# A change to a kernel

A Trainium2 kernel in raw Bass. Each change is traced through the code before it is run; then its result is given, and at the end why.

## The inputs

From the reference program:

~~~python
kernel_name = 'mk_seq_postln_d2_jaxref_r8_9a7290'
~~~

The reference program's inputs, by name, type and shape:

~~~text
L0_attn_hidden_states: float32 [8, 512, 128]
L0_attn_Wq: float32 [128, 1024]
L0_attn_Wk: float32 [128, 1024]
L0_attn_Wv: float32 [128, 1024]
L0_attn_Wo: float32 [1024, 128]
L0_attn_rel_bias_table: float32 [32, 16]
L0_ffn_gate_W: float32 [128, 8]
L0_ffn_gate_b: float32 [8]
L0_ffn_W1: float32 [8, 128, 256]
L0_ffn_b1: float32 [8, 256]
L0_ffn_W2: float32 [8, 256, 128]
L0_ffn_b2: float32 [8, 128]
L0_ffn_ln_gamma: float32 [128]
L0_ffn_ln_beta: float32 [128]
L1_attn_qkv_w: float32 [128, 384]
L1_attn_qkv_b: float32 [384]
L1_attn_qn_scale: float32 [8]
L1_attn_qn_bias: float32 [8]
L1_attn_kn_scale: float32 [8]
L1_attn_kn_bias: float32 [8]
L1_attn_ttt_gate: float32 [128, 512]
L1_attn_ttt_val: float32 [128, 512]
L1_attn_ttt_proj: float32 [512, 128]
L1_attn_proj_w: float32 [128, 128]
L1_attn_proj_b: float32 [128]
L1_ffn_norm_weight: float32 [128]
L1_ffn_router_weight: float32 [16, 128]
L1_ffn_router_bias: float32 [16]
L1_ffn_fc1_weight: float32 [16, 512, 128]
L1_ffn_fc1_bias: float32 [16, 512]
L1_ffn_fc2_weight: float32 [16, 128, 512]
L1_ffn_fc2_bias: float32 [16, 128]
~~~

## The kernel

This version passes the check below. Parts that the changes do not touch are left out, as marked.

~~~python
from contextlib import ExitStack
import math
import numpy as np
import concourse.bass as bass
from concourse import mybir
from concourse.alu_op_type import AluOpType as ALU
F32 = mybir.dt.float32
F32R = mybir.dt.float32r
BF16 = mybir.dt.bfloat16
I32 = mybir.dt.int32
U32 = mybir.dt.uint32
ACT = mybir.ActivationFunctionType
AX = mybir.AxisListType
P = 128
D = 128
BATCH, SEQ = 8, 512
N_TOK = BATCH * SEQ
TILES = N_TOK // P
CHUNKS = N_TOK // 512
HEADS, D_KV = 16, 64
BUCKETS, MAX_DIST = 32, 128
# ... lines 22 to 32 left out
class Core:
# ... lines 34 to 37 left out
    def sem(self, name):
        self.n += 1
        self.semaphores.append(self.nc.alloc_semaphore(f"{name}_{self.n}"))
        return self.semaphores[-1]
# ... lines 42 to 45 left out
    def sb(self, stack, name, shape, dt=F32):
        self.n += 1
        return stack.enter_context(self.nc.sbuf_tensor(f"{name}_{self.n}", shape, dt))
    def ps(self, stack, name, shape, dt=F32):
        self.n += 1
        return stack.enter_context(self.nc.psum_tensor(f"{name}_{self.n}", shape, dt))
def prepare(core, ins, keep):
    nc = core.nc
    x, ident = keep["x"], keep["ident"]
# ... lines 55 to 58 left out
    with ExitStack() as st:
        whole = [core.sb(st, n, [P, HEADS * D_KV]) for n in ("wq", "wk", "wv")]
        onehot = core.sb(st, "onehot", [BUCKETS, 2 * SEQ])
        table = core.sb(st, "table", [BUCKETS, HEADS])
# ... lines 63 to 66 left out
        w_in = [core.sem(f"w_in{i}") for i in range(3)]
        block = st.enter_context(nc.Block())
# ... lines 69 to 79 left out
        def _(pool):
            pool.memset(ident[:, :], 0.0).then_inc(zeroed, 1)
            pool.wait_ge(zeroed, 1)
            pool.affine_select(out=ident[:, :], in_=ident[:, :], compare_op=ALU.not_equal, fill=1.0,
                               base=0, pattern=[[-1, P]], channel_multiplier=1)
        @block.tensor
        def _(pe):
            pe.wait_ge(b_in, 32)
            for c in range(2):
                mm = pe.matmul(line_ps[c][:, :], table[:, :], onehot[:, c * SEQ:(c + 1) * SEQ], start=True, stop=True)
            mm.then_inc(line_done, 1)
        @block.scalar
        def _(act):
            act.wait_ge(line_done, 1)
            for c in range(2):
                act.copy(line[:, c * SEQ:(c + 1) * SEQ], line_ps[c][:, :]).then_inc(line_copied, 1)
            for i in range(3):
                act.wait_ge(w_in[i], 16)
                act.activation(parts[i][0][:, :], whole[i][:, :], ACT.Copy, scale=scales[i]).then_inc(w_hi_ready, 1)
        @block.vector
        def _(dve):
            for i in range(3):
                dve.wait_ge(w_hi_ready, i + 1)
                dve.scalar_tensor_tensor(parts[i][1][:, :], whole[i][:, :], scales[i], parts[i][0][:, :].bitcast(F32), ALU.mult, ALU.subtract)
BIAS_W = SEQ + (SEQ // P - 1) * P
def transpose_tokens(core, src, dst, ident):
    nc = core.nc
    with ExitStack() as st:
        bank = [core.ps(st, f"tt{i}", [P, 4, P]) for i in range(4)]
        turn_done, by_act, by_dve = core.sem("tt_done"), core.sem("tt_by_act"), core.sem("tt_by_dve")
        block = st.enter_context(nc.Block())
        @block.tensor
        def _(pe):
            for c in range(CHUNKS):
                if c >= 4:
                    pe.wait_ge(by_act if c % 2 == 0 else by_dve, (c - 4) // 2 + 1)
                for j in range(4):
                    mm = pe.transpose(bank[c % 4][:, j, :], src[:, 4 * c + j, :], ident[:, :])
                mm.then_inc(turn_done, 1)
        @block.scalar
        def _(act):
            for c in range(0, CHUNKS, 2):
                act.wait_ge(turn_done, c + 1)
                act.copy(dst[:, c * 512:(c + 1) * 512], bank[c % 4][:, :, :].rearrange("p a b -> p (a b)")).then_inc(by_act, 1)
        @block.vector
        def _(dve):
            for c in range(1, CHUNKS, 2):
                dve.wait_ge(turn_done, c + 1)
                dve.tensor_copy(dst[:, c * 512:(c + 1) * 512], bank[c % 4][:, :, :].rearrange("p a b -> p (a b)")).then_inc(by_dve, 1)
def transpose_parts(core, src, parts, ident):
    nc = core.nc
    hi, lo = parts
    with ExitStack() as st:
        bank = [core.ps(st, f"tp{i}", [P, 4, P]) for i in range(4)]
        turn_done, hi_ready, lo_ready = core.sem("tp_done"), core.sem("tp_hi"), core.sem("tp_lo")
        block = st.enter_context(nc.Block())
        @block.tensor
        def _(pe):
            for c in range(CHUNKS):
                if c >= 4:
                    pe.wait_ge(lo_ready, c - 3)
                for j in range(4):
                    mm = pe.transpose(bank[c % 4][:, j, :], src[:, 4 * c + j, :], ident[:, :])
                mm.then_inc(turn_done, 1)
        @block.scalar
        def _(act):
            for c in range(CHUNKS):
                act.wait_ge(turn_done, c + 1)
                act.copy(hi[:, c * 512:(c + 1) * 512], flat(bank[c % 4][:, :, :])).then_inc(hi_ready, 1)
        @block.vector
        def _(dve):
            for c in range(CHUNKS):
                dve.wait_ge(hi_ready, c + 1)
                dve.tensor_tensor(lo[:, c * 512:(c + 1) * 512], flat(bank[c % 4][:, :, :]), hi[:, c * 512:(c + 1) * 512].bitcast(F32),
                                  ALU.subtract).then_inc(lo_ready, 1)
PASSES = ((0, 0), (0, 1), (1, 0))
def attention(core, ins, keep):
    nc = core.nc
    x, ident, wo, bias = (keep[k] for k in ("x", "ident", "wo", "bias"))
# ... lines 159 to 161 left out
    PAIRS = HEADS // 2
    STEPS = PAIRS * BATCH
# ... lines 164 to 166 left out
    with ExitStack() as st:
# ... lines 168 to 177 left out
        bank = lambda name: core.ps(st, name, [P, SEQ])
# ... lines 179 to 184 left out
        exp_done = [core.sem(f"exp_done{a}") for a in range(2)]
        bias_in, wo_in = [core.sem(f"bias_in{i}") for i in range(HEADS // 2)], core.sem("wo_in")
        block = st.enter_context(nc.Block())
# ... lines 188 to 194 left out
        def _(sp):
            for h in range(HEADS):
                src = bass.AP(bias_line.tensor, h * 2 * SEQ, [[1, P], [1, BIAS_W]])
                sp.dma_start(bias[:, h, :], src).then_inc(bias_in[h // 2], 16)
                if h in (2, 3):
                    half = slice((h - 2) * D_KV, (h - 1) * D_KV)
                    sp.dma_start(wo[half, :, :], ins["L0_attn_Wo"].rearrange("(h p) d -> p h d", p=D_KV)).then_inc(wo_in, 16)
# ... lines 202 to 473 left out
class Norms:
    GROUPS, G = 4, TILES // 4
    def __init__(self, core, st, scales=1):
# ... lines 477 to 484 left out
    def of(self, g):
# ... lines 486 to 489 left out
    def moments(self, dve, g, k):
        of, raw = self.of(g), self.raw
        if k == 0:
            dve.wait_ge(self.seen, self.G * (g + 1))
            dve.tensor_tensor(self.sums[:, of], raw[:, of, 1], raw[:, of, 4], ALU.add).then_inc(self.summed, 1)
        elif k == 1:
            dve.tensor_tensor(self.apart[:, of], raw[:, of, 1], raw[:, of, 4], ALU.subtract).then_inc(self.parted, 1)
        elif k == 2:
            dve.tensor_tensor(self.spread[:, of], raw[:, of, 2], raw[:, of, 5], ALU.add).then_inc(self.pooled, 1)
        elif k == 3:
            dve.wait_ge(self.parted, g + 1)
            dve.scalar_tensor_tensor(self.square[:, of], self.apart[:, of], 0.25, self.apart[:, of], ALU.mult, ALU.mult).then_inc(self.squared, 1)
        elif k == 4:
            dve.wait_ge(self.pooled, g + 1)
            dve.wait_ge(self.squared, g + 1)
            dve.scalar_tensor_tensor(self.var[:, of], self.spread[:, of], 1.0 / D, self.square[:, of], ALU.mult, ALU.add).then_inc(self.var_ready, 1)
        elif k == 6:
            dve.wait_ge(self.rooted, g + 1)
            dve.reciprocal(self.inv[:, :, of], self.std[:, :, of]).then_inc(self.inv_ready, 1)
        elif k == 7:
            dve.wait_ge(self.summed, g + 1)
            dve.wait_ge(self.inv_ready, g + 1)
            dve.scalar_tensor_tensor(self.shift[:, of], self.sums[:, of], -0.5, self.inv[:, 0, of], ALU.mult, ALU.mult).then_inc(self.shift_ready, 1)
# ... lines 513 to 515 left out
    def root(self, act, g):
        act.wait_ge(self.var_ready, g + 1)
        act.activation(self.std[:, 0, self.of(g)], self.var[:, self.of(g)], ACT.Sqrt, bias=self.eps[:, 0:1]).then_inc(self.rooted, 1)
    def apply(self, act, x, t):
        return act.activation(x[:, t, :], x[:, t, :], ACT.Identity, bias=self.shift[:, t:t + 1], scale=self.inv[:, 0, t:t + 1])
def steps(eng, step, total, lag, peel, period=2):
    for n in range(peel):
        step(n, n % period)
    with eng.Fori(peel // period, total // period) as i:
        for p in range(period):
            step(period * i + p, p)
    for n in range(total, total + lag):
        step(n, n % period)
# ... lines 529 to 543 stand in the diff
        @block.gpsimd
# ... lines 545 to 554 stand in the diff
            def then(instruction):
                done[0] += 1
                instruction.then_inc(did, 1)
                dve.wait_ge(did, done[0])
            then(dve.tensor_tensor(w[:, :, :], logit_ps[:, :, :], along(gb), ALU.add))
            then(dve.tensor_reduce(m[:, :], w[:, :, :], AX.X, ALU.max))
            then(dve.tensor_tensor(w[:, :, :], w[:, :, :], over(m[:, :]), ALU.subtract))
            dve.wait_ge(exp_done, 1)
# ... lines 563 to 565 left out
            dve.wait_ge(rank_ready, 1)
            for i in range(2):
                then(dve.tensor_reduce(top[:, i, :], w[:, :, :], AX.X, ALU.max))
                then(dve.tensor_tensor(t[:, :, :], w[:, :, :], over(top[:, i, :]), ALU.is_equal))
                then(dve.tensor_tensor(t[:, :, :], t[:, :, :], along(rank), ALU.mult))
                then(dve.tensor_reduce(m[:, :], t[:, :, :], AX.X, ALU.max))
# ... lines 572 to 580 stand in the diff
    R, K = 2, SLOT_TILES
    with ExitStack() as st:
        ones, before = core.sb(st, "ones", [P, P]), core.sb(st, "before", [P, P])
        lane, tile_no = core.sb(st, "lane", [P, P]), core.sb(st, "tile_no", [P, K])
        token_tile, token_line, pair = core.sb(st, "token_tile", [P, TILES]), core.sb(st, "token_line", [P, 1]), core.sb(st, "pair", [P, TILES, 2])
        carry_t, carry_e = core.sb(st, "carry_t", [P, R * E_0, TILES]), core.sb(st, "carry_e", [P, R, E_0])
        total, run, slot = (core.sb(st, n, [P, R * E_0, TILES]) for n in ("total", "run", "slot"))
        groups_i, groups, upto, base = core.sb(st, "groups_i", [P, R, E_0], I32), *(core.sb(st, n, [P, R, E_0]) for n in ("groups", "upto", "base"))
        owned, owner = core.sb(st, "owned", [P, R, K, E_0]), core.sb(st, "owner", [P, R, K])
        place, place_i = core.sb(st, "place", [P, R, TILES]), core.sb(st, "place_i", [P, R, TILES], I32)
        digit_i, low, high = core.sb(st, "digit_i", [P, 2, R, TILES], I32), core.sb(st, "low", [P, R, TILES]), core.sb(st, "high", [P, R, TILES])
# ... lines 592 to 599 left out
        ones_ready, const_ready, counted, did, low_ready, sq_ready, in_lane_ready, what_ready, looked_up, paired, pair_out = (core.sem(n) for n in names)
        block = st.enter_context(nc.Block())
        CONSTS = 8
        @block.sync
        def _(sp):
            sp.wait_ge(paired, 2)
            sp.dma_start(keep["x_rows"].rearrange("(t p) d -> p t d", p=P)[:, :, D:], pair[:, :, :]).then_inc(pair_out, 16)
            sp.wait_ge(pair_out, 16)
# ... lines 608 to 623 left out
        def _(pe):
# ... lines 625 to 627 left out
            pe.matmul(total_ps[:, :, :, :].rearrange("p i t e -> p (i t e)"), ones[:, :],
                      hot[:, :, :, :].rearrange("p i t e -> p (i t e)"), start=True, stop=True).then_inc(counted, 1)
# ... lines 630 to 648 left out
        def _(dve):
            n = 0
            def then(instruction):
                nonlocal n
                n += 1
                instruction.then_inc(did, 1)
                dve.wait_ge(did, n)
# ... lines 656 to 680 left out
            for i in range(R):
                then(dve.tensor_tensor(in_tile[i][:, :, :], over(high[:, i, :]), tile_no[:, :].unsqueeze(1).to_broadcast([P, TILES, K]), ALU.is_equal))
                if i == 0:
                    dve.tensor_tensor(what[0][:, :, 0, :], in_tile[0][:, :, :], over(token_tile[:, :]), ALU.mult).then_inc(what_ready, 1)
                    dve.tensor_scalar(what[0][:, :, 1, :], in_tile[0][:, :, :], token_line[:, 0:1], None, ALU.mult).then_inc(what_ready, 1)
                    dve.tensor_tensor(in_lane[0][:, :, :], low[:, 0, :].unsqueeze(2).to_broadcast([P, TILES, P]),
                                      lane[:, :].unsqueeze(1).to_broadcast([P, TILES, P]), ALU.is_equal).then_inc(in_lane_ready, 1)
# ... lines 688 to 690 left out
            for i in range(R):
                then(dve.tensor_tensor(owned[:, i, :, :], upto[:, i, :].unsqueeze(1).to_broadcast([P, K, E_0]),
                                       tile_no[:, :].unsqueeze(2).to_broadcast([P, K, E_0]), ALU.is_le))
            then(dve.tensor_reduce(owner[:, :, :], owned[:, :, :, :], AX.X, ALU.add))
            then(dve.tensor_scalar(expert[:, :, :], owner[:, :, :], float(E_0 - 1), None, ALU.min))
            then(dve.tensor_copy(home[:, :], place[:, 1, :]))
            for i in range(R):
                dve.wait_ge(looked_up, i + 1)
                then(dve.tensor_copy(line[i][:, :], back_ps[i][:, 1, :]))
# ... lines 700 to 841 stand in the diff
    GROUPS, G = 4, TILES // 4
    with ExitStack() as st:
        f = core.sb(st, "f", [P, TILES, D])
# ... lines 845 to 847 left out
        did, finished = core.sem("fdid"), core.sem("finished")
# ... lines 849 to 851 left out
        block = st.enter_context(nc.Block())
# ... lines 853 to 856 left out
        def _(pool):
            for t in range(TILES):
                pool.indirect_dma_start(out=f[:, t, :], out_offset=None, in_=keep["last_rows"],
                                        in_offset=bass.IndirectOffsetOnAxis(ap=keep["home"][:, t:t + 1], axis=0)).then_inc(fetched[t // G], 16)
        @block.vector
        def _(dve):
            n = 0
            def then(instruction):
                nonlocal n
                n += 1
                instruction.then_inc(did, 1)
                dve.wait_ge(did, n)
# ... lines 869 to 918 left out
                if g < GROUPS:
                    square(1, g)
            act.wait_ge(finished, TILES)
# ... lines 922 to 928 stand in the diff
        BANKS = 6
        bank = [core.ps(st, f"tt{i}", [P, 4, P]) for i in range(BANKS)]
        by_act, by_dve, turn_done, even_copied, odd_copied = (core.sem(n) for n in ("by_act", "by_dve", "turn_done", "even_copied", "odd_copied"))
        block = st.enter_context(nc.Block())
        G = norms.G
        @block.sync
        def _(sp):
            def store(g):
                if g < LAST:
                    sp.wait_ge(by_act, G * (g + 1))
                else:
                    sp.wait_ge(by_dve, G)
# ... lines 941 to 951 stand in the diff
            sp.dma_start(beta[:, :], ins["L0_ffn_ln_beta"].partition_broadcast(P)).then_inc(w_in, 16)
            store(LAST)
        @block.gpsimd
        def _(pool):
            norms.constants(pool)
        @block.vector
        def _(dve):
            def copy_odd(c):
                dve.wait_ge(turn_done, c + 1)
                dve.tensor_copy(xT[:, c * 512:(c + 1) * 512], flat(bank[c % BANKS][:, :, :])).then_inc(odd_copied, 1)
# ... lines 962 to 977 left out
        def _(act):
            def copy_even(c):
                act.wait_ge(turn_done, c + 1)
                act.copy(xT[:, c * 512:(c + 1) * 512], flat(bank[c % BANKS][:, :, :])).then_inc(even_copied, 1)
# ... lines 982 to 994 left out
        def _(pe):
# ... lines 996 to 1012 left out
            pe.wait_ge(g_in, 32)
# ... lines 1014 to 1018 left out
def ffn_0(core, ins, keep):
    nc = core.nc
    keep["x_rows"] = nc.dram_tensor("x_rows", [N_TOK, D + 2], F32, kind="Internal").ap()
# ... lines 1022 to 1033 stand in the diff
        with ExitStack() as ph:
            keep["logit_ps"] = core.ps(ph, "logit_ps", [P, TILES, E_0])
            enter_ffn_0(core, ins, keep, gamma, beta)
            keep["hot"] = core.sb(ph, "hot", [P, 2, TILES, E_0])
            keep["top"] = core.sb(ph, "top", [P, 2, TILES])
            gates_0(core, ins, keep)
            places_0(core, keep)
# ... lines 1041 to 1044 left out
HID = 512
HC = HID // P
NS_A, NS_B, NS_C, NS_ITERS = 3.4445, -4.775, 2.0315, 5
LR, TTT_STEPS = 0.1, 2
def qkv(core, ins, keep):
    nc = core.nc
    xT, qk, v = keep["xT"], keep["qk"], keep["v"]
    GROUPS, G = 8, TILES // 8
    with ExitStack() as st:
# ... lines 1054 to 1064 left out
        block = st.enter_context(nc.Block())
        group = lambda g: slice(g * G, (g + 1) * G)
        def finish(eng, g, did):
            heads = qk[:, group(g), :].rearrange("p t (h d) -> p (t h) d", d=HD)
            wide = lambda v: v[:, group(g), :].rearrange("p t h -> p (t h)").unsqueeze(2).to_broadcast([P, G * 2 * TTT_HEADS, HD])
            eng.wait_ge(inv_ready, g + 1)
            eng.tensor_tensor(heads, heads, wide(inv), ALU.mult).then_inc(did, 1)
            for k, (other, op) in enumerate(((scale, ALU.mult), (shift, ALU.add))):
                eng.wait_ge(did, 3 * (g // 2) + k + 1)
                eng.tensor_tensor(qk[:, group(g), :], qk[:, group(g), :], other[:, :].unsqueeze(1).to_broadcast([P, G, 2 * D]), op).then_inc(did, 1)
# ... lines 1075 to 1138 left out
def ttt_grads(core, keep, grad_ps):
    nc = core.nc
    qk, v, kT, ident = (keep[k] for k in ("qk", "v", "k_parts", "ident"))
    wp = keep["proj"]
    dwg_ps, dwv_ps, dwp_ps = grad_ps
    RING = 4
    with ExitStack() as st:
        sb = lambda name, shape: [core.sb(st, f"{name}{i}", shape) for i in range(2)]
# ... lines 1147 to 1151 left out
        hT, dp, dpT, du, dv = sb("hT", [P, HC, P]), sb("dp", [P, D]), [parts(f"dpT{i}", [P, P]) for i in range(2)], sb("du", [P, HID]), sb("dv", [P, HID])
# ... lines 1153 to 1160 left out
        block = st.enter_context(nc.Block())
        run = lambda eng, step: steps(eng, step, TILES, 3, RING, RING)
        live = lambda n: not isinstance(n, int) or 0 <= n < TILES
# ... lines 1164 to 1266 left out
        def _(dve):
# ... lines 1268 to 1270 left out
            def step(n, r):
# ... lines 1272 to 1299 left out
                if live(m):
                    dve.wait_ge(pred_done, m + 1)
                    row = v[:, bass.ds(m, 1), :].rearrange("p a d -> p (a d)")
                    dve.tensor_tensor(dp[q][:, :], pred_ps[:, 0, :], row, ALU.subtract).then_inc(dp_ready, 1)
            run(dve, step)
def newton_schulz(core, keep, grad_ps):
    nc = core.nc
    ident, ones = keep["ident"], keep["ones"]
# ... lines 1308 to 1311 left out
    with ExitStack() as st:
# ... lines 1313 to 1317 left out
        A, A2, BA, B, B2, T, T2, G = (([core.sb(st, f"{n}{m}", [P, P]) for m in range(M)])
                                      for n in ("A", "A2", "BA", "B", "B2", "T", "T2", "G"))
# ... lines 1320 to 1322 left out
        x_ps = [flat(g[:, :, :]) if len(g.shape) == 3 else g[:, :] for g in grad_ps]
# ... lines 1324 to 1332 left out
        block = st.enter_context(nc.Block())
        first = [X[0][:, :], X[1][:, :], flat(XT[2][:, :, :])]
        second = [flat(XT[0][:, :, :]), flat(XT[1][:, :, :]), X[2][:, :]]
        PAIRS = 2
# ... lines 1337 to 1457 left out
def ttt_output(core, ins, keep):
    nc = core.nc
    x, qT, wpT = (keep[k] for k in ("x", "q_parts", "projT"))
    with ExitStack() as st:
# ... lines 1462 to 1467 left out
        hT = [core.sb(st, f"ohT{i}", [P, HC, SEQ]) for i in range(2)]
# ... lines 1469 to 1473 left out
        block = st.enter_context(nc.Block())
        @block.sync
        def _(sp):
            sp.dma_start(pw[:, :], ins["L1_attn_proj_w"]).then_inc(p_in, 16)
            sp.dma_start(pb[:, :], ins["L1_attn_proj_b"].partition_broadcast(P)).then_inc(p_in, 16)
        @block.gpsimd
        def _(pool):
            pool.wait_ge(p_in, 32)
            pool.tensor_tensor(x[:, :, :], x[:, :, :], pb[:, :].unsqueeze(1).to_broadcast([P, TILES, D]), ALU.add).then_inc(biased, 1)
        @block.tensor
        def _(pe):
# ... lines 1485 to 1490 left out
            def hidden(k, c):
# ... lines 1492 to 1530 left out
        def _(dve):
# ... lines 1532 to 1534 left out
            def step(n, p):
# ... lines 1536 to 1546 left out
                if not isinstance(n, int) or n >= 1:
# ... lines 1548 to 1551 left out
                    rows = x[:, bass.ds(4 * k, 4), :]
                    dve.tensor_tensor(rows, rows, o_ps[1 - p][:, :, :], ALU.add).then_inc(added, 1)
            steps(dve, step, CHUNKS, 1, 4)
def ttt_layer(core, ins, keep):
    nc = core.nc
    with ExitStack() as st:
# ... lines 1558 to 1561 left out
        w_in, ones_ready, proj_turned, proj_copied = (core.sem(n) for n in ("w_in", "ones_ready", "proj_turned", "proj_copied"))
# ... lines 1563 to 1568 left out
            def _(sp):
                sp.dma_start(keep["qkv_w"][:, :], ins["L1_attn_qkv_w"]).then_inc(p_in, 16)
                sp.dma_start(keep["qkv_b"][:, :], ins["L1_attn_qkv_b"].partition_broadcast(P)).then_inc(p_in, 16)
                for i, name in enumerate(("qn_scale", "qn_bias", "kn_scale", "kn_bias")):
                    sp.dma_start(keep["small"][:, i, :], ins["L1_attn_" + name].partition_broadcast(P)).then_inc(p_in, 16)
                sp.dma_start(keep["gate"][:, :], ins["L1_attn_ttt_gate"]).then_inc(w_in, 16)
                sp.dma_start(keep["val"][:, :], ins["L1_attn_ttt_val"]).then_inc(w_in, 16)
                sp.dma_start(keep["proj"][:, :, :], ins["L1_attn_ttt_proj"].rearrange("(c p) d -> p c d", p=P)).then_inc(w_in, 16)
        transpose_tokens(core, keep["x"], keep["xT"], keep["ident"])
        qkv(core, ins, keep)
        with ExitStack() as ph:
            bank = core.ps(ph, "bank", [P, HID])
            block = ph.enter_context(nc.Block())
            @block.gpsimd
            def _(pool):
                pool.memset(keep["ones"][:, :], 1.0).then_inc(ones_ready, 1)
            @block.tensor
            def _(pe):
                pe.wait_ge(w_in, 48)
                for c in range(HC):
                    mm = pe.transpose(bank[:, c * P:(c + 1) * P], keep["proj"][:, c, :], keep["ident"][:, :])
                mm.then_inc(proj_turned, 1)
            @block.vector
            def _(dve):
                dve.wait_ge(proj_turned, 1)
                dve.tensor_copy(keep["projT"][:, :], bank[:, :]).then_inc(proj_copied, 1)
# ... lines 1595 to 1597 left out
        for _ in range(TTT_STEPS):
# ... lines 1599 to 1606 left out
FC = F_1 // P
SEG = P // E_1
CAP = N_TOK // E_1
HALVES = CAP // P
RING, W_RING = 4, 4
ROW_W = D + E_1
ACC_W = D + 4
def route_1(core, ins, keep):
    nc = core.nc
    x, xT, rows, by_expert, ident = (keep[k] for k in ("x", "xT", "rows", "by_expert", "ident"))
    with ExitStack() as st:
# ... lines 1618 to 1624 left out
        bank = [core.ps(st, f"tt{i}", [P, 4, P]) for i in range(4)]
# ... lines 1626 to 1628 left out
        (r_in, w_in, copied, turned, by_act, ratio_ready, row_ready, turn_done, xT_ready, logits_done, wide_done, wide_ready, spread, did, exp_done) = (
            core.sem(n) for n in ("r_in", "w_in", "copied", "turned", "by_act", "ratio_ready", "row_ready", "turn_done", "xT_ready", "logits_done",
                                  "wide_done", "wide_ready", "spread", "did", "exp_done"))
        block = st.enter_context(nc.Block())
        G, GROUPS = norms.G, norms.GROUPS
        @block.sync
        def _(sp):
            sp.dma_start(rw[:, :], ins["L1_ffn_router_weight"]).then_inc(w_in, 16)
            sp.dma_start(rb_col[:, :], ins["L1_ffn_router_bias"].rearrange("(e a) -> e a", a=1)).then_inc(w_in, 16)
            sp.dma_start(nw[:, :], ins["L1_ffn_norm_weight"].partition_broadcast(P)).then_inc(r_in, 16)
            for c in range(CHUNKS):
                sp.wait_ge(wide_ready, c + 1)
                sp.dma_start(by_expert[c * E_1:(c + 1) * E_1, :], wide[:, c, :]).then_inc(spread, 16)
            sp.wait_ge(spread, 16 * CHUNKS)
        @block.gpsimd
        def _(pool):
            norms.constants(pool)
        @block.vector
        def _(dve):
# ... lines 1648 to 1651 left out
            def row(t):
# ... lines 1653 to 1738 left out
def choose_1(core, ins, keep):
    nc = core.nc
    by_expert, slots, ident = keep["by_expert"], keep["slots"], keep["ident"]
    BITS = 31
    with ExitStack() as st:
        i32 = lambda name, shape: core.sb(st, name, shape, I32)
        diff, same, before = i32("diff", [P, P]), core.sb(st, "same", [P, P]), core.sb(st, "before", [P, P])
        same_r = core.sb(st, "same_r", [P, P], F32R)
        junk = core.sb(st, "junk", [P, SEQ])
        count = core.sb(st, "count", [P, 2], F32R)
# ... lines 1749 to 1751 left out
        consts, same_ready, counted, summed, did = (core.sem(n) for n in ("consts", "same_ready", "counted", "summed", "did"))
        rows, b1_all, b2_all = (keep[k] for k in ("rows", "b1_all", "b2_all"))
        rows_out, acc_cleared, b2_in, w_in, b_ready = (keep[k] for k in ("rows_out", "acc_cleared", "b2_in", "w_in", "b_ready"))
        zero, b1_rows = core.sb(st, "zero", [P, ACC_W]), core.sb(st, "b1_rows", [E_1 * FC, P])
        zeroed, b1_in, b_turned = (core.sem(n) for n in ("zeroed", "b1_in", "b_turned"))
# ... lines 1757 to 1760 left out
            def _(sp):
                sp.dma_start(b1_rows[:, :], ins["L1_ffn_fc1_bias"].rearrange("e (c p) -> (e c) p", p=P)).then_inc(b1_in, 16)
                sp.dma_start(keep["rows_dram"].rearrange("(t p) w -> p t w", p=P), rows[:, :, :]).then_inc(rows_out, 16)
                for e in range(W_RING):
                    sp.dma_start(keep["ew1"][e][:, :, :], ins["L1_ffn_fc1_weight"][e, :, :].rearrange("(c p) d -> p c d", p=P)).then_inc(w_in[e], 16)
                    sp.dma_start(keep["ew2"][e][:, :], ins["L1_ffn_fc2_weight"][e, :, :]).then_inc(w_in[e], 16)
                sp.dma_start(b2_all[:, :], ins["L1_ffn_fc2_bias"].rearrange("e d -> (e d)").partition_broadcast(P)).then_inc(b2_in, 16)
            @block.scalar
            def _(act):
                act.wait_ge(b_turned, 1)
                act.copy(b1_all[:, :], b_ps[:, :]).then_inc(b_ready, 1)
            @block.gpsimd
            def _(pool):
                pool.iota(diff[:, :], pattern=[[-1, P]], base=P, channel_multiplier=1).then_inc(consts, 1)
                pool.memset(zero[:, :], 0.0).then_inc(zeroed, 1)
                pool.wait_ge(zeroed, 1)
                pool.dma_start(keep["acc_dram"].rearrange("(t p) w -> p t w", p=P),
                               zero[:, :].unsqueeze(1).to_broadcast([P, TILES, ACC_W])).then_inc(acc_cleared, 16)
# ... lines 1779 to 1811 left out
            def _(pe):
                for r in range(BITS + 1):
                    if r == BITS // 2:
                        pe.wait_ge(b1_in, 16)
                        pe.transpose(b_ps[:, :], b1_rows[:, :], ident[0:E_1 * FC, 0:E_1 * FC]).then_inc(b_turned, 1)
                    pe.wait_ge(counted, r + 1)
                    pe.matmul(sum_ps[:, 0:2], same_r[:, :], count[:, :], start=True, stop=True).then_inc(summed, 1)
# ... lines 1819 to 1831 left out
            def _(pool):
                pool.affine_select(out=before[:, :], in_=same[:, :], compare_op=ALU.is_gt, fill=0.0, base=0,
                                   pattern=[[1, P]], channel_multiplier=-1).then_inc(before_ready, 1)
                pool.memset(ones[:, :], 1.0).then_inc(ones_ready, 1)
# ... lines 1836 to 1880 left out
        G = 8
        H = [core.sb(st, f"H{i}", [P, G, E_1, 16]) for i in range(2)]
        L = [core.sb(st, f"L{i}", [P, G, E_1, 16]) for i in range(2)]
# ... lines 1884 to 1893 left out
        block = st.enter_context(nc.Block())
# ... lines 1895 to 1897 left out
        def _(pool):
            pool.iota(nums[:, :], pattern=[[1, 16]], base=0, channel_multiplier=0, allow_small_or_imprecise_dtypes=True).then_inc(tables, 1)
            pool.iota(token[:, :], pattern=[[P, TILES]], base=0, channel_multiplier=1, allow_small_or_imprecise_dtypes=True).then_inc(tables, 1)
            pool.iota(p_i[:, :], pattern=[[0, 16]], base=0, channel_multiplier=1).then_inc(tables, 1)
        @block.scalar
        def _(act):
            act.wait_ge(tables, 2)
            for r in range(ROUNDS):
                act.wait_ge(l_ready, r + 1)
                for t in range(G):
                    row = flat(L[r % 2][:, t, :, :])
                    weigh = act.activation(row, row, ACT.Copy, scale=token[:, r * G + t:r * G + t + 1])
                weigh.then_inc(weighed, 1)
# ... lines 1911 to 1958 left out
    slots, ident, b1_all, b2_all = (keep[k] for k in ("slots", "ident", "b1_all", "b2_all"))
    rows_dram, acc_dram = keep["rows_dram"], keep["acc_dram"]
    w1, w2, w_in = keep["ew1"], keep["ew2"], keep["w_in"]
    with ExitStack() as st:
        ring = lambda name, shape, k: [core.sb(st, f"{name}{i}", shape) for i in range(k)]
        w1T, w2T = ring("w1T", [P, FC, P], 2), ring("w2T", [P, FC, D], 3)
        xe, gate = ring("xe", [P, HALVES, ROW_W], RING), ring("gate", [P, HALVES], RING)
        xeT, hT, y = ring("xeT", [P, CAP], 2), ring("ehT", [P, FC, CAP], 2), ring("ey", [P, HALVES, ACC_W], RING)
        w_ps = [core.ps(st, f"w_ps{i}", [P, FC, P]) for i in range(2)]
        h_ps = [core.ps(st, f"eh_ps{i}", [P, 2, CAP]) for i in range(2)]
        x_ps = [core.ps(st, f"x_ps{i}", [P, CAP]) for i in range(2)]
        y_ps = [core.ps(st, f"y_ps{i}", [P, HALVES, D]) for i in range(2)]
# ... lines 1971 to 1974 left out
        gathered = [core.sem(f"gathered{i}") for i in range(RING)]
        block = st.enter_context(nc.Block())
# ... lines 1977 to 1979 left out
        def _(sp):
            for n in range(W_RING, E_1):
                r = n % W_RING
                sp.wait_ge(w_turned, 2 * (n - W_RING) + 2)
                sp.dma_start(w1[r][:, :, :], ins["L1_ffn_fc1_weight"][n, :, :].rearrange("(c p) d -> p c d", p=P)).then_inc(w_in[r], 16)
                sp.dma_start(w2[r][:, :], ins["L1_ffn_fc2_weight"][n, :, :]).then_inc(w_in[r], 16)
# ... lines 1986 to 2126 left out
        G, GROUPS = norms.G, norms.GROUPS
# ... lines 2128 to 2132 left out
        block = st.enter_context(nc.Block())
# ... lines 2134 to 2145 left out
        def _(pool):
            norms.constants(pool)
# ... lines 2148 to 2185 left out
        keep["rows"] = core.sb(st, "rows", [P, TILES, ROW_W])
# ... lines 2187 to 2195 left out
            keep["w_in"] = [core.sem(f"w_in{i}") for i in range(W_RING)]
# ... lines 2197 to 2199 left out
def build(nc, ins, out, stop="all"):
    core = Core(nc)
    with ExitStack() as st:
        keep = {
            "x": core.sb(st, "x", [P, TILES, D]),
            "ident": core.sb(st, "ident", [P, P]),
            "bias_line": nc.dram_tensor("bias_line", [HEADS, 2 * SEQ], F32, kind="Internal").ap(),
        }
# ... lines 2208 to 2212 left out
            keep["bias"] = core.sb(attn, "bias", [P, HEADS, BIAS_W])
# ... lines 2214 to 2228 left out
    ins = {name: nc.dram_tensor(name, a.shape, mybir.dt.from_np(a.dtype), kind="ExternalInput").ap()
           for name, a in arrays.items()}
    out = nc.dram_tensor("out", (BATCH, SEQ, D), F32, kind="ExternalOutput").ap()
    build(nc, ins, out)
    result = run(nc, [arrays], core_ids=[0])
    return result.results[0]["out"]
~~~

## The check

Each version is built for the chip and then run in the instruction-level simulator with its race detector on. The run must end, and the outputs must be finite and agree with the reference within bounds. A version can fail by a data race, a semaphore race, a deadlock, NaN or inf, wrong values, a read of memory that it has not written, or a refusal by the build. The simulator fills memory that was never written with NaN and refuses most reads of bytes that still belong to an earlier tile.

## Change 1, to the kernel above

~~~diff
--- before.py
+++ after.py
@@ -529,15 +529,18 @@
 def flat(ap):
     return ap.rearrange("p a b -> p (a b)")
 E_0, H_0 = 8, 256
+W1_W = H_0 + H_0 // P
 def gates_0(core, ins, keep):
     nc = core.nc
-    hot, top, gb = keep["hot"], keep["top"], keep["gb"]
+    hot, top, gb, w1, b1_rows, ident = (keep[k] for k in ("hot", "top", "gb", "w1", "b1_rows", "ident"))
+    B1_ROWS = E_0 * H_0 // P
     with ExitStack() as st:
         w, t = core.sb(st, "w", [P, TILES, E_0]), core.sb(st, "t", [P, TILES, E_0])
         rank = core.sb(st, "rank", [P, E_0])
         m, r = core.sb(st, "m", [P, TILES]), core.sb(st, "r", [P, TILES])
         logit_ps = keep["logit_ps"]
-        did, exp_done, rank_ready = (core.sem(n) for n in ("did", "exp_done", "rank_ready"))
+        b1_ps = core.ps(st, "b1_ps", [P, B1_ROWS])
+        did, exp_done, rank_ready, b1_turned = (core.sem(n) for n in ("did", "exp_done", "rank_ready", "b1_turned"))
         block = st.enter_context(nc.Block())
         over = lambda v: v.unsqueeze(2).to_broadcast([P, TILES, E_0])
         along = lambda v: v[:, :].unsqueeze(1).to_broadcast([P, TILES, E_0])
@@ -545,10 +548,16 @@
         def _(pool):
             pool.iota(rank[:, :], pattern=[[-1, E_0]], base=E_0, channel_multiplier=0,
                       allow_small_or_imprecise_dtypes=True).then_inc(rank_ready, 1)
+        @block.tensor
+        def _(pe):
+            pe.wait_ge(keep["b1_in"], 16)
+            pe.matmul(b1_ps[:, :], b1_rows[:, :], ident[0:B1_ROWS, 0:B1_ROWS], start=True, stop=True).then_inc(b1_turned, 1)
         @block.scalar
         def _(act):
             act.wait_ge(did, 3)
             act.activation(w[:, :, :], w[:, :, :], ACT.Exp).then_inc(exp_done, 1)
+            act.wait_ge(b1_turned, 1)
+            act.copy(w1[:, :, H_0:], b1_ps[:, :].rearrange("p (e f) -> p e f", e=E_0))
         @block.vector
         def _(dve):
             done = [0]
@@ -572,9 +581,7 @@
                 then(dve.tensor_tensor(hot[:, i, :, :], along(rank), over(m[:, :]), ALU.is_equal))
                 if i == 0:
                     then(dve.scalar_tensor_tensor(w[:, :, :], hot[:, 0, :, :], -4.0, w[:, :, :], ALU.mult, ALU.add))
-PAIR = 1
-SLOT_GROUPS = (N_TOK + E_0 * (PAIR * P - 1)) // (PAIR * P) + 1
-SLOT_TILES = PAIR * SLOT_GROUPS
+SLOT_TILES = (N_TOK + E_0 * (P - 1)) // P + 1
 def places_0(core, keep):
     nc = core.nc
     hot, top, source, expert, home = (keep[k] for k in ("hot", "top", "source", "expert", "home"))
@@ -700,142 +707,143 @@
                 then(dve.scalar_tensor_tensor(source[:, i, :], back_ps[i][:, 0, :], float(P), line[i][:, :], ALU.mult, ALU.add))
 def experts_0(core, keep, i):
     nc = core.nc
-    w1, w2, b1, b2, ident = (keep[k] for k in ("w1", "w2", "b1", "b2", "ident"))
+    w1, w2, b2, ident = (keep[k] for k in ("w1", "w2", "b2", "ident"))
     source, expert = keep["source"], keep["expert"]
     table, result = (keep["x_rows"], keep["mid_rows"]) if i == 0 else (keep["mid_rows"], keep["last_rows"])
     IN_W, OUT_W = table.shape[1], result.shape[1]
     X_AT, WEIGHT_AT, SUM_AT = (0, D, D) if i == 0 else (D, 2 * D, 0)
-    G, F, ROW_RING, X_RING = PAIR, H_0 // P, 4, 8
-    GROUPS = SLOT_GROUPS
+    F, ROW_RING, X_RING, W_RING = H_0 // P, 4, 8, 3
     with ExitStack() as st:
         ring = lambda name, shape, k, dt=F32: [core.sb(st, f"{name}{j}", shape, dt) for j in range(k)]
-        xg, row = ring("xg", [P, G, IN_W], X_RING), ring("row", [P, G, OUT_W], ROW_RING)
-        xgT, hs, hT, y = ring("xgT", [P, G, P], 2), ring("hs", [P, G, H_0], 2), ring("hT", [P, G, F, P], 2), ring("y", [P, G, D], 2)
+        xg, row = ring("xg", [P, IN_W], X_RING), ring("row", [P, OUT_W], ROW_RING)
+        own, xgT, hT, y = ring("own", [P, W1_W], W_RING), ring("xgT", [P, P], 2), ring("hT", [P, F, P], 2), ring("y", [P, D], 2)
         bank = lambda name: [core.ps(st, f"{name}{j}", [P, 512]) for j in range(2)]
-        x_ps, h_ps, t_ps, y_ps = bank("x_ps"), bank("h_ps"), bank("t_ps"), bank("y_ps")
-        names = ("x_turned", "x_ready", "h_done", "hs_ready", "h_turned", "hT_ready", "y_done", "y_ready", "row_ready")
-        (x_turned, x_ready, h_done, hs_ready, h_turned, hT_ready, y_done, y_ready, row_ready) = (core.sem(n) for n in names)
+        x_ps, h_ps, y_ps = bank("x_ps"), bank("h_ps"), bank("y_ps")
+        names = ("x_turned", "x_ready", "own_ready", "h_done", "hT_by_act", "hT_by_dve", "y_done", "y_ready", "row_ready")
+        (x_turned, x_ready, own_ready, h_done, hT_by_act, hT_by_dve, y_done, y_ready, row_ready) = (core.sem(n) for n in names)
         gathered, sent = [core.sem(f"gathered{j}") for j in range(X_RING)], [core.sem(f"sent{j}") for j in range(ROW_RING)]
         block = st.enter_context(nc.Block())
-        live = lambda m: 0 <= m < GROUPS
-        STEPS = GROUPS + 3
-        def expert_of(eng, m):
-            return eng.value_load(expert[0:1, i, m:m + 1], min_val=0, max_val=E_0 - 1)
+        live = lambda m: 0 <= m < SLOT_TILES
+        STEPS = SLOT_TILES + 2
+        def experts_of(eng, m):
+            _, four = nc.values_load_multi_w_load_instructions(
+                expert[0:1, i, m:m + 4], engines=[eng.engine], min_val=0, max_val=E_0 - 1,
+                skip_runtime_bounds_check_because="places_0 writes the smaller of a count and E_0 - 1")
+            return four
         @block.gpsimd
         def _(pool):
             if i == 0:
                 pool.wait_ge(keep["x_out"], 64)
-            for n in range(GROUPS):
+            for n in range(SLOT_TILES):
                 r = n % X_RING
                 if n >= X_RING:
                     pool.wait_ge(row_ready, n - X_RING + 1)
-                for g in range(G):
-                    k = G * n + g
-                    pool.indirect_dma_start(out=xg[r][:, g, :], out_offset=None, in_=table,
-                                            in_offset=bass.IndirectOffsetOnAxis(ap=source[:, i, k:k + 1], axis=0)).then_inc(gathered[r], 16)
+                pool.indirect_dma_start(out=xg[r][:, :], out_offset=None, in_=table,
+                                        in_offset=bass.IndirectOffsetOnAxis(ap=source[:, i, n:n + 1], axis=0)).then_inc(gathered[r], 16)
         @block.tensor
         def _(pe):
             def turn_rows(n):
-                pe.wait_ge(gathered[n % X_RING], 16 * G * (n // X_RING + 1))
+                pe.wait_ge(gathered[n % X_RING], 16 * (n // X_RING + 1))
                 if n >= 2:
                     pe.wait_ge(x_ready, n - 1)
-                for g in range(G):
-                    mm = pe.transpose(x_ps[n % 2][:, g * P:(g + 1) * P], xg[n % X_RING][:, g, 0:D], ident[:, :])
-                mm.then_inc(x_turned, 1)
-            def first_layer(m, e):
+                pe.transpose(x_ps[n % 2][:, 0:P], xg[n % X_RING][:, 0:D], ident[:, :]).then_inc(x_turned, 1)
+            def first_layer(m):
+                pe.wait_ge(own_ready, m + 1)
                 pe.wait_ge(x_ready, m + 1)
                 if m >= 2:
-                    pe.wait_ge(hs_ready, m - 1)
-                for g in range(G):
-                    mm = pe.matmul(h_ps[m % 2][:, g * H_0:(g + 1) * H_0], xgT[m % 2][:, g, :], flat(w1[:, bass.ds(e, 1), :]), start=True, stop=True)
+                    pe.wait_ge(hT_by_act, m - 1)
+                    pe.wait_ge(hT_by_dve, m - 1)
+                for f in range(F):
+                    mm = pe.matmul(h_ps[m % 2][:, f * P:(f + 1) * P], own[m % W_RING][:, f * P:(f + 1) * P], xgT[m % 2][:, :], start=True, stop=True)
                 mm.then_inc(h_done, 1)
-            def turn_hidden(m):
-                pe.wait_ge(hs_ready, m + 1)
-                if m >= 2:
-                    pe.wait_ge(hT_ready, m - 1)
-                for g in range(G):
-                    for f in range(F):
-                        k = F * g + f
-                        mm = pe.transpose(t_ps[m % 2][:, k * P:(k + 1) * P], hs[m % 2][:, g, f * P:(f + 1) * P], ident[:, :])
-                mm.then_inc(h_turned, 1)
             def second_layer(m, e):
-                pe.wait_ge(hT_ready, m + 1)
+                pe.wait_ge(hT_by_act, m + 1)
+                pe.wait_ge(hT_by_dve, m + 1)
                 if m >= 2:
                     pe.wait_ge(y_ready, m - 1)
-                for g in range(G):
-                    for f in range(F):
-                        mm = pe.matmul(y_ps[m % 2][:, g * D:(g + 1) * D], hT[m % 2][:, g, f, :], w2[:, bass.ds(F * e + f, 1), :].rearrange("p a d -> p (a d)"),
-                                       start=(f == 0), stop=(f == F - 1))
+                for f in range(F):
+                    mm = pe.matmul(y_ps[m % 2][:, 0:D], hT[m % 2][:, f, :], w2[:, bass.ds(F * e + f, 1), :].rearrange("p a d -> p (a d)"),
+                                   start=(f == 0), stop=(f == F - 1))
                 mm.then_inc(y_done, 1)
             if i == 0:
-                pe.wait_ge(keep["w_in"], 96)
-            owner = {}
+                pe.wait_ge(keep["w_in"], 80)
             for n in range(STEPS):
                 if live(n):
-                    owner[n] = expert_of(pe, n)
                     turn_rows(n)
                 if live(n - 1):
-                    first_layer(n - 1, owner[n - 1])
+                    first_layer(n - 1)
                 if live(n - 2):
-                    turn_hidden(n - 2)
-                if live(n - 3):
-                    second_layer(n - 3, owner[n - 3])
+                    if (n - 2) % 4 == 0:
+                        four = experts_of(pe, n - 2)
+                    second_layer(n - 2, four[(n - 2) % 4])
         @block.scalar
         def _(act):
+            four = None
+            def copy_own(n):
+                nonlocal four
+                if n % 4 == 0:
+                    four = experts_of(act, n)
+                if n >= W_RING:
+                    act.wait_ge(hT_by_act, n - W_RING + 1)
+                    act.wait_ge(hT_by_dve, n - W_RING + 1)
+                act.copy(own[n % W_RING][:, :], flat(w1[:, bass.ds(four[n % 4], 1), :])).then_inc(own_ready, 1)
+            def hidden(m):
+                act.wait_ge(h_done, m + 1)
+                if m >= 2:
+                    act.wait_ge(y_done, m - 1)
+                act.activation(hT[m % 2][:, 0, :], h_ps[m % 2][:, 0:P], ACT.Relu,
+                               bias=own[m % W_RING][:, H_0:H_0 + 1]).then_inc(hT_by_act, 1)
+            if i == 0:
+                act.wait_ge(keep["w_in"], 80)
+            copy_own(0)
+            copy_own(1)
             for n in range(STEPS):
                 if live(n):
                     act.wait_ge(x_turned, n + 1)
                     if n >= 2:
                         act.wait_ge(h_done, n - 1)
-                    act.copy(flat(xgT[n % 2][:, :, :]), x_ps[n % 2][:, 0:G * P]).then_inc(x_ready, 1)
-                m = n - 2
-                if live(m):
-                    act.wait_ge(h_turned, m + 1)
-                    if m >= 2:
-                        act.wait_ge(y_done, m - 1)
-                    act.activation(hT[m % 2][:, :, :, :].rearrange("p g f k -> p (g f k)"), t_ps[m % 2][:, 0:G * F * P], ACT.Relu).then_inc(hT_ready, 1)
+                    act.copy(xgT[n % 2][:, :], x_ps[n % 2][:, 0:P]).then_inc(x_ready, 1)
+                if live(n - 1):
+                    hidden(n - 1)
+                if live(n + 2):
+                    copy_own(n + 2)
         @block.vector
         def _(dve):
-            def hidden(m, e):
+            def hidden(m):
                 dve.wait_ge(h_done, m + 1)
                 if m >= 2:
-                    dve.wait_ge(h_turned, m - 1)
-                dve.tensor_tensor(hs[m % 2][:, :, :], h_ps[m % 2][:, 0:G * H_0].rearrange("p (g h) -> p g h", g=G),
-                                  b1[:, bass.ds(e, 1), :].to_broadcast([P, G, H_0]), ALU.add).then_inc(hs_ready, 1)
+                    dve.wait_ge(y_done, m - 1)
+                dve.tensor_scalar(hT[m % 2][:, 1, :], h_ps[m % 2][:, P:2 * P], own[m % W_RING][:, H_0 + 1:H_0 + 2], 0.0,
+                                  ALU.add, ALU.max).then_inc(hT_by_dve, 1)
             def add_row(m, e):
-                x_row, r = xg[m % X_RING], m % ROW_RING
-                old = lambda g: x_row[:, g, X_AT:X_AT + D]
+                rows, r = xg[m % X_RING], m % ROW_RING
+                x_row, weight = rows[:, X_AT:X_AT + D], rows[:, WEIGHT_AT:WEIGHT_AT + 1]
                 dve.wait_ge(y_done, m + 1)
-                dve.tensor_tensor(y[m % 2][:, :, :], y_ps[m % 2][:, 0:G * D].rearrange("p (g d) -> p g d", g=G),
-                                  b2[:, bass.ds(e, 1), :].to_broadcast([P, G, D]), ALU.add).then_inc(y_ready, 1)
+                dve.tensor_tensor(y[m % 2][:, :], y_ps[m % 2][:, 0:D], flat(b2[:, bass.ds(e, 1), :]), ALU.add).then_inc(y_ready, 1)
                 dve.wait_ge(y_ready, m + 1)
                 if m >= ROW_RING:
                     dve.wait_ge(sent[r], 16 * (m // ROW_RING))
                 if i == 0:
-                    dve.scalar_tensor_tensor(row[r][:, :, 0:D], y[m % 2][:, :, :], 0.5, x_row[:, :, X_AT:X_AT + D], ALU.mult, ALU.add)
-                    dve.tensor_copy(row[r][:, :, 2 * D:], x_row[:, :, WEIGHT_AT + 1:])
-                for g in range(G):
-                    last = dve.scalar_tensor_tensor(row[r][:, g, SUM_AT:SUM_AT + D], y[m % 2][:, g, :], x_row[:, g, WEIGHT_AT:WEIGHT_AT + 1],
-                                                    old(g), ALU.mult, ALU.add)
-                last.then_inc(row_ready, 1)
+                    dve.scalar_tensor_tensor(row[r][:, 0:D], y[m % 2][:, :], 0.5, x_row, ALU.mult, ALU.add)
+                    dve.tensor_copy(row[r][:, 2 * D:], rows[:, WEIGHT_AT + 1:])
+                dve.scalar_tensor_tensor(row[r][:, SUM_AT:SUM_AT + D], y[m % 2][:, :], weight, x_row, ALU.mult, ALU.add).then_inc(row_ready, 1)
             if i == 0:
-                dve.wait_ge(keep["w_in"], 96)
-            owner = {}
-            for n in range(STEPS):
-                if live(n):
-                    owner[n] = expert_of(dve, n)
+                dve.wait_ge(keep["w_in"], 80)
+            for n in range(1, STEPS):
                 if live(n - 1):
-                    hidden(n - 1, owner[n - 1])
-                if live(n - 3):
-                    add_row(n - 3, owner[n - 3])
+                    hidden(n - 1)
+                if live(n - 2):
+                    if (n - 2) % 4 == 0:
+                        four = experts_of(dve, n - 2)
+                    add_row(n - 2, four[(n - 2) % 4])
         @block.sync
         def _(sp):
-            for m in range(GROUPS):
+            for m in range(SLOT_TILES):
                 r = m % ROW_RING
                 sp.wait_ge(row_ready, m + 1)
-                sp.dma_start(result.rearrange("(j p) w -> p j w", p=P)[:, G * m:G * (m + 1), :], row[r][:, :, :]).then_inc(sent[r], 16)
+                sp.dma_start(result.rearrange("(j p) w -> p j w", p=P)[:, m, :], row[r][:, :]).then_inc(sent[r], 16)
             for r in range(ROW_RING):
-                sp.wait_ge(sent[r], 16 * (GROUPS // ROW_RING))
+                sp.wait_ge(sent[r], 16 * (SLOT_TILES // ROW_RING))
 def finish_0(core, keep, gamma, beta):
     nc = core.nc
     x = keep["x"]
@@ -922,7 +930,7 @@
 def enter_ffn_0(core, ins, keep, gamma, beta):
     nc = core.nc
     x, xT, ident = keep["x"], keep["xT"], keep["ident"]
-    w1, w2, b1, b2, gw, gb, g_in, w_in, x_out = (keep[k] for k in ("w1", "w2", "b1", "b2", "gw", "gb", "g_in", "w_in", "x_out"))
+    w1, w2, b2, gw, gb, g_in, w_in, x_out = (keep[k] for k in ("w1", "w2", "b2", "gw", "gb", "g_in", "w_in", "x_out"))
     LAST = Norms.GROUPS - 1
     with ExitStack() as st:
         norms = Norms(core, st)
@@ -941,11 +949,11 @@
                 sp.dma_start(keep["x_rows"].rearrange("(t p) d -> p t d", p=P)[:, norms.of(g), 0:D], x[:, norms.of(g), :]).then_inc(x_out, 16)
             sp.dma_start(gw[:, :], ins["L0_ffn_gate_W"]).then_inc(g_in, 16)
             sp.dma_start(gb[:, :], ins["L0_ffn_gate_b"].partition_broadcast(P)).then_inc(g_in, 16)
-            sp.dma_start(w1[:, :, :], ins["L0_ffn_W1"].rearrange("e d h -> d e h")).then_inc(w_in, 16)
+            sp.dma_start(w1[:, :, 0:H_0], ins["L0_ffn_W1"].rearrange("e d h -> d e h")).then_inc(w_in, 16)
             sp.dma_start(w2[:, :, :], ins["L0_ffn_W2"].rearrange("e (f p) d -> p (e f) d", p=P)).then_inc(w_in, 16)
             store(0)
-            sp.dma_start(flat(b1[:, :, :]), ins["L0_ffn_b1"].rearrange("e h -> (e h)").partition_broadcast(P)).then_inc(w_in, 16)
             store(1)
+            sp.dma_start(keep["b1_rows"][:, :], ins["L0_ffn_b1"].rearrange("e (f p) -> (e f) p", p=P)).then_inc(keep["b1_in"], 16)
             sp.dma_start(flat(b2[:, :, :]), ins["L0_ffn_b2"].rearrange("e d -> (e d)").partition_broadcast(P)).then_inc(w_in, 16)
             sp.dma_start(gamma[:, :], ins["L0_ffn_ln_gamma"].partition_broadcast(P)).then_inc(w_in, 16)
             store(2)
@@ -1022,12 +1030,12 @@
     keep["mid_rows"] = nc.dram_tensor("mid_rows", [SLOT_TILES * P, 2 * D + 1], F32, kind="Internal").ap()
     keep["last_rows"] = nc.dram_tensor("last_rows", [SLOT_TILES * P, D], F32, kind="Internal").ap()
     with ExitStack() as st:
-        keep["w1"] = w1 = core.sb(st, "w1", [P, E_0, H_0])
-        keep["w2"] = w2 = core.sb(st, "w2", [P, E_0 * H_0 // P, D])
-        keep["b1"] = b1 = core.sb(st, "b1", [P, E_0, H_0])
-        keep["b2"] = b2 = core.sb(st, "b2", [P, E_0, D])
+        keep["w1"] = core.sb(st, "w1", [P, E_0, W1_W])
+        keep["w2"] = core.sb(st, "w2", [P, E_0 * H_0 // P, D])
+        keep["b2"] = core.sb(st, "b2", [P, E_0, D])
+        keep["b1_rows"], keep["b1_in"] = core.sb(st, "b1_rows", [E_0 * H_0 // P, P]), core.sem("b1_in")
         keep["source"] = core.sb(st, "source", [P, 2, SLOT_TILES], U32)
-        keep["expert"], keep["home"] = core.sb(st, "expert", [P, 2, SLOT_GROUPS], I32), core.sb(st, "home", [P, TILES], U32)
+        keep["expert"], keep["home"] = core.sb(st, "expert", [P, 2, SLOT_TILES], I32), core.sb(st, "home", [P, TILES], U32)
         gamma, beta = core.sb(st, "gamma", [P, D]), core.sb(st, "beta", [P, D])
         keep["w_in"], keep["x_out"] = w_in, x_out = core.sem("w_in"), core.sem("x_out")
         keep["gw"], keep["gb"], keep["g_in"] = gw, gb, g_in = core.sb(st, "gw", [P, E_0]), core.sb(st, "gb", [P, E_0]), core.sem("g_in")
~~~

### Trace

1. The hunks, in order.
   - `gates_0`: new PSUM tensor `b1_ps` [128,16], semaphore `b1_turned`, a PE matmul of `b1_rows`, and an ACT copy into `w1[:, :, H_0:]`.
   - `SLOT_TILES` loses `PAIR`.
   - `experts_0`: `hs`, `t_ps`, `b1` go. A ring `own` (3 slots of 258) holds one expert's W1 and biases. The first layer writes hidden values already transposed, and ACT and DVE each finish one half of `hT`. Expert numbers load four at a time.
   - `enter_ffn_0`: the b1 broadcast DMA becomes a [16,128] DMA on `b1_in`; `w_in` drops to five DMAs.
   - `ffn_0`: allocations follow.

2. Constants. `SLOT_TILES` = (4096 + 8·127)//128 + 1 = 39 + 1 = 40, the same as before with `PAIR` = 1. `expert` was [P,2,40] and stays so. 40 is divisible by 4, so `expert[0:1, i, m:m + 4]` at m = 36 ends at 40, in bounds. The final `sent` wait is 16·10 for four slots. The printed remainder contains no use of `PAIR`, `SLOT_GROUPS` or `keep["b1"]`; the left-out lines of `places_0` cannot be checked for them.

3. Is 80 the right count for `w_in`? The increments are w1, w2, b2, gamma and beta: 5·16 = 80. PE, ACT and DVE all wait for it when i == 0. ACT is the new reader of `w1`, and `act.wait_ge(keep["w_in"], 80)` stands before `copy_own(0)`.

4. Bias path. `b1_rows` row 2e+f holds b1[e, f·128 + p]. The matmul has lhsT [16,128] and moving operand `ident[0:16, 0:16]`, so `b1_ps`[p, 2e+f] = b1[e, 128f+p]. PE waits `b1_in` ≥ 16, one DMA. ACT waits `b1_turned`, then copies [P,8,2] into columns 256 and 257 of each expert. The w1 DMA writes only columns 0:256, so the bytes are disjoint. The copy has no increment; its next reader is ACT itself, in `experts_0`, after two block ends with `places_0` between. `parts[i][1]` in `prepare` likewise relies on a block end.

5. Could `b1_ps` share a bank with `logit_ps` (32·8·4 = 1 KiB), which DVE reads while PE writes? `core.ps` shows no padding. In the expert stage of layer 1, `x_ps` is a ring of two [P, CAP] tensors. `by_expert` is filled by 8 chunks of `E_1` rows, which suggests E_1 = 16, CAP = 256 and 1 KiB per tensor. Such a ring would put its two slots in one bank unless tensors are padded to banks. This supports padding without proving it; the allocator is not printed.

6. First layer. lhsT `own[...][:, f*P:(f+1)*P]` is [d, 128 hidden] and the moving `xgT` is [d, tokens], so `h_ps` columns f·128.. hold hidden block f by token. The two groups both use `start=True` in one bank, but each is a single matmul over disjoint columns. The Trainium skill's PSUM page says `first_mm` clears bits and not data, so block 0 survives. Bias `own[:, H_0 + f]` is per hidden row: correct for both ACT's Relu and DVE's add then max. `hT[:, f, :]` then feeds `w2` tile F·e+f, with `start` on f = 0 and `stop` on f = 1.

7. The `own` ring. `copy_own(3)` overwrites slot 0 after `hT_by_act` ≥ 1 and `hT_by_dve` ≥ 1. Both follow `h_done` ≥ 1, so the matmuls, ACT's bias read and DVE's scalar read of slot 0 are finished. In general `copy_own(k+2)` waits for k, and ACT has just issued `hidden(k-1)`, which makes k. ACT's read of its own copy is ordered: `h_done` m+1 comes from PE after `own_ready` m+1.

8. Remaining hazards.
   - `x_ps`: `turn_rows(2)` waits `x_ready` ≥ 1.
   - `xgT[0]`: ACT at n = 2 waits `h_done` ≥ 1.
   - `h_ps[0]`: `first_layer(2)` waits both hT counters ≥ 1.
   - `hT[m%2]`: both writers wait `y_done` ≥ m-1.
   - `y_ps`: `second_layer(m)` waits `y_ready` ≥ m-1.
   - `xg`: refilled after `row_ready` n-7, which follows PE's transpose and DVE's reads.
   - `row`: waits `sent`.

9. Deadlock? Trip n = 20. PE's `first_layer(19)` wants `own_ready` 20, given at ACT trip 17, `x_ready` 20, given at the top of ACT trip 19, and hT counts 18, from trip 18. ACT's trip 19 needs `x_turned` 20 (PE trip 19) and `h_done` 18 (PE trip 18). `second_layer(18)` wants hT counts 19 (`hidden(18)`, trip 19), whose `h_done` 19 is PE trip 19 work. DVE's `add_row(16)` precedes `hidden(18)` and needs `y_done` 17, from PE trip 18. Last trips: `hidden(39)` at n = 40, `second_layer(39)` at n = 41, STEPS = 42. Every wait points backwards.

10. Expert values. PE, ACT and DVE each reload `four` at a multiple of 4, after the last use of the previous four in their own order. ACT's `four` is used only by `copy_own`, called in order 0..39. The loader call's name and keywords cannot be checked from the printed lines.

11. Do ACT and DVE now touch one bank at once? After `h_done` m+1, ACT reads `h_ps[m % 2][:, 0:P]` and DVE reads `h_ps[m % 2][:, P:2 * P]`. Each `h_ps` is [P,512], exactly one bank, and no wait separates the two. The Trainium skill's PSUM page states that any two engines on one bank and quadrant collide on silicon, reads against reads included, even at disjoint columns. On hardware this is a genuine hazard. In the check, though, the two accesses are reads of disjoint bytes with no writer between them: PE's next write waits for both. Whether the race detector counts a read pair as a bank conflict is not shown.

12. Space. `b1` (8 KiB per partition) and `hs` go; `own` adds 3·1032 bytes and `b1_rows` 512. The six experts' PSUM tensors fill 6 of 8 banks. `tensor_scalar` takes an fp32 [P,1] operand and an immediate, which VectorE allows.

13. Weighing. Values, counts and write orderings close. The riskiest new access is the pair of unordered reads in step 11. `pe.wait_ge(hT_by_act, m - 1)` and its `hT_by_dve` twin close the write side, and only the read pair stays open. A bank conflict is the one serious alternative; the forecast is a pass, held with moderate confidence.

Verdict before the run: it passes the check (chance of passing: 66 in 100).

### Result

The version failed with a data race.

~~~text
PsumBankConflict: PSUM bank conflict (core 0): Activation READ(h_ps0_235) and the earlier DVE READ(h_ps0_235) both use PSUM bank 2, partitions 0-31, and nothing orders them: the earlier instruction is DVE instruction #2312 and engine Activation is only synchronized with DVE instructions through #2311.
Prior Instruction I-17456 : DVE TensorScalarPtr wait:S[h_done_242]>=1 out=[dt.float32@hT0_229_set+128:[[256, 128], [1, 128]]] in=[dt.float32@h_ps0_235_set+128:[[512, 128], [1, 128]], dt.float32@own0_224_set+257:[[258, 128], [1, 1]], 0] op0=AluOpType.add reverse0=False op1=AluOpType.max reverse1=False apply_transpose=False is_tensor_scalar_addr=False is_scalar_tensor_tensor=False is_tensor_tensor_scan=False negate_second_output=False  update:S[hT_by_dve_244]++1
Current Instruction I-16807 : ACT Activation wait:S[h_done_242]>=1 out=[dt.float32@hT0_229_set:[[256, 128], [1, 128]]] in=[dt.float32@h_ps0_235_set:[[512, 128], [1, 128]], dt.float32@own0_224_set+256:[[258, 128], [1, 1]], 1, 0] func=ActivationFunctionType.Relu  update:S[hT_by_act_243]++1
~~~

## Trying a fix

Step 11 found this fault. Activation I-16807 and DVE I-17456 both wait only `h_done_242` and read `h_ps0_235`, bank 2. DVE #2312 lies beyond Activation's #2311. The two halves need separate banks; the removed `t_ps` frees two, so no added wait serializes the readers.

~~~diff
--- before.py
+++ after.py
@@ -719,5 +719,6 @@
         own, xgT, hT, y = ring("own", [P, W1_W], W_RING), ring("xgT", [P, P], 2), ring("hT", [P, F, P], 2), ring("y", [P, D], 2)
         bank = lambda name: [core.ps(st, f"{name}{j}", [P, 512]) for j in range(2)]
-        x_ps, h_ps, y_ps = bank("x_ps"), bank("h_ps"), bank("y_ps")
+        x_ps, y_ps = bank("x_ps"), bank("y_ps")
+        h_ps = [bank(f"h_ps{f}_") for f in range(F)]
         names = ("x_turned", "x_ready", "own_ready", "h_done", "hT_by_act", "hT_by_dve", "y_done", "y_ready", "row_ready")
         (x_turned, x_ready, own_ready, h_done, hT_by_act, hT_by_dve, y_done, y_ready, row_ready) = (core.sem(n) for n in names)
@@ -755,5 +756,5 @@
                     pe.wait_ge(hT_by_dve, m - 1)
                 for f in range(F):
-                    mm = pe.matmul(h_ps[m % 2][:, f * P:(f + 1) * P], own[m % W_RING][:, f * P:(f + 1) * P], xgT[m % 2][:, :], start=True, stop=True)
+                    mm = pe.matmul(h_ps[f][m % 2][:, 0:P], own[m % W_RING][:, f * P:(f + 1) * P], xgT[m % 2][:, :], start=True, stop=True)
                 mm.then_inc(h_done, 1)
             def second_layer(m, e):
@@ -792,5 +793,5 @@
                 if m >= 2:
                     act.wait_ge(y_done, m - 1)
-                act.activation(hT[m % 2][:, 0, :], h_ps[m % 2][:, 0:P], ACT.Relu,
+                act.activation(hT[m % 2][:, 0, :], h_ps[0][m % 2][:, 0:P], ACT.Relu,
                                bias=own[m % W_RING][:, H_0:H_0 + 1]).then_inc(hT_by_act, 1)
             if i == 0:
@@ -814,5 +815,5 @@
                 if m >= 2:
                     dve.wait_ge(y_done, m - 1)
-                dve.tensor_scalar(hT[m % 2][:, 1, :], h_ps[m % 2][:, P:2 * P], own[m % W_RING][:, H_0 + 1:H_0 + 2], 0.0,
+                dve.tensor_scalar(hT[m % 2][:, 1, :], h_ps[1][m % 2][:, 0:P], own[m % W_RING][:, H_0 + 1:H_0 + 2], 0.0,
                                   ALU.add, ALU.max).then_inc(hT_by_dve, 1)
             def add_row(m, e):
~~~

Each 2 KiB tensor of `h_ps` now has one reading engine, and `first_layer` still waits for both readers before reusing a pair, while `h_done` rides on the last matmul. The PSUM total becomes 2 + 4 + 2 = 8 banks, which the kernel before the change also used here. No semaphore count moves. The remaining risk is a later fault that the early stop hid, such as the unprinted loader or a value error; a pass is likely. Chance of passing: 87 in 100.

The patched version passed the check.

The pass confirms that the conflict is gone and that eight PSUM banks fit here. The patched version was not run on a chip. The patch cures the fault: ACT and DVE may still read at the same time, now from different banks, and no wait was added. It gives up no part of the change, only the two banks that `t_ps` had left free.

## Why change 1 failed

The rule that decides the case comes from the message and from the Trainium skill's PSUM page: two engines may not use one bank and quadrant unordered, reads against reads included, even at disjoint columns. Before the change only DVE read `h_ps` and only ACT read `t_ps`.

A run on a chip could go wrong too: the page reports `PSUM_COLLISION` and mostly wrong data for colliding readers. This kernel itself was not run on a chip.

The trace in hindsight. Step 11 found the exact pair and the skill rule, then closed it with "Whether the race detector counts a read pair as a bank conflict is not shown". The check runs with a race detector on, and the page defines the conflict per bank and quadrant with reads included. That was reason enough to forecast a failure. Step 13 then named the read pair as the riskiest access and a bank conflict as the one serious alternative, yet still forecast a pass.

Step 8 checked `h_ps` against PE's refill, not reader against reader.

Step 12's "six experts' PSUM tensors fill 6 of 8 banks" is right, and the two banks left over are what the patched version uses. Step 5's padding argument was indirect, but not the cause. Step 9's trip numbers hold.

To carry over. When a change lets two engines use one PSUM tensor, as when its evacuation is split between ScalarE and VectorE, check that their accesses lie in different banks or in different 32-partition quadrants, or that a wait orders the engines; disjoint columns and read-only access do not make it safe.
